# A change to a kernel

A Trainium2 kernel in Tile for eight cores. Each change is traced through the code before it is run; then its result is given, and at the end why.

## The inputs

From the reference program:

~~~python
kernel_name = 'mk_prb_d1_jaxref_r8_ce2649'
_drawn_inputs = setup_float32
def setup_float32(seed: int=0):
    np.random.seed(seed)
    _w = jnp.asarray
    def _L0_attn_setup():
        import jax, jax.numpy as jnp
        import numpy as np
        N_HEADS = 16
        D_HEAD = 128
        D_MODEL = 256
        MAXLEN = 256
        key = jax.random.key(0)
        ks = jax.random.split(key, 9)
        b, t = (2, 256)
        hd = N_HEADS * D_HEAD
        init = 0.02
        return {'x': jax.random.normal(ks[0], (b, t, D_MODEL), dtype=jnp.float32), 'Wq': jax.random.normal(ks[1], (D_MODEL, hd), dtype=jnp.float32) * init, 'bq': jnp.zeros((hd,), dtype=jnp.float32), 'Wk': jax.random.normal(ks[2], (D_MODEL, hd), dtype=jnp.float32) * init, 'bk': jnp.zeros((hd,), dtype=jnp.float32), 'Wv': jax.random.normal(ks[3], (D_MODEL, hd), dtype=jnp.float32) * init, 'bv': jnp.zeros((hd,), dtype=jnp.float32), 'Wo': jax.random.normal(ks[4], (hd, D_MODEL), dtype=jnp.float32) * init, 'bo': jnp.zeros((D_MODEL,), dtype=jnp.float32)}
    _L0_attn_in = _L0_attn_setup()
    def _L0_ffn_setup():
        import jax, jax.numpy as jnp
        import numpy as np
        DIM_IN = 256
        DIM_HIDDEN = 1024
        key = jax.random.key(0)
        k_x, k_g, k_u, k_d = jax.random.split(key, 4)
        s_in = 1.0 / np.sqrt(DIM_IN)
        s_hid = 1.0 / np.sqrt(DIM_HIDDEN)
        x = jax.random.normal(k_x, (4, 256, DIM_IN), dtype=jnp.float32)
        w_gate = jax.random.uniform(k_g, (DIM_HIDDEN, DIM_IN), jnp.float32, -s_in, s_in)
        w_up = jax.random.uniform(k_u, (DIM_HIDDEN, DIM_IN), jnp.float32, -s_in, s_in)
        w_down = jax.random.uniform(k_d, (DIM_IN, DIM_HIDDEN), jnp.float32, -s_hid, s_hid)
        return {'x': x, 'w_gate': w_gate, 'w_up': w_up, 'w_down': w_down}
    _L0_ffn_in = _L0_ffn_setup()
    _d = {'L0_attn_x': _L0_attn_in['x'], 'L0_attn_Wq': _L0_attn_in['Wq'], 'L0_attn_bq': _L0_attn_in['bq'], 'L0_attn_Wk': _L0_attn_in['Wk'], 'L0_attn_bk': _L0_attn_in['bk'], 'L0_attn_Wv': _L0_attn_in['Wv'], 'L0_attn_bv': _L0_attn_in['bv'], 'L0_attn_Wo': _L0_attn_in['Wo'], 'L0_attn_bo': _L0_attn_in['bo'], 'L0_ffn_w_gate': _L0_ffn_in['w_gate'], 'L0_ffn_w_up': _L0_ffn_in['w_up'], 'L0_ffn_w_down': _L0_ffn_in['w_down']}
    _x0 = _d['L0_attn_x']
    _d['L0_attn_x'] = jax.random.normal(jax.random.fold_in(jax.random.key(0), 1), (4, 1024, 256), dtype=_x0.dtype)
    del _x0
    return _d
def setup_float32(seed=0):
    import zlib
    import numpy as np
    out = dict(_drawn_inputs(seed))
    spreads = {'L0_attn_bq': (0.0, 0.8),
     'L0_attn_bk': (0.0, 0.8),
     'L0_attn_bv': (0.0, 0.1),
     'L0_attn_bo': (0.0, 0.1)}
    factors = {'L0_attn_Wq': 8.0, 'L0_attn_Wk': 8.0}
    for name, (base, spread) in spreads.items():
        noise = np.random.default_rng([zlib.crc32(name.encode()), seed]).standard_normal(out[name].shape)
        drawn = base * np.exp(spread * noise) if base else spread * noise
        out[name] = jnp.asarray(drawn.astype(out[name].dtype))
    for name, factor in factors.items():
        out[name] = (out[name] * factor).astype(out[name].dtype)
    return out
def setup_inputs():
    return {k: jnp.asarray(v).astype(jnp.bfloat16) for k, v in setup_float32(0).items()}
~~~

## The kernel

This version passes the check below.

~~~python
from concourse import bass, mybir
from concourse.libnrt import (
    PhysicalAddress,
    get_dma_mask_from_physical,
    logical_to_physical_core_id,
)
BF = mybir.dt.bfloat16
F32 = mybir.dt.float32
ACTF = mybir.ActivationFunctionType
ALU = mybir.AluOpType
AX = mybir.AxisListType
SCALE = 128.0 ** -0.5
EPS = 1e-5
I32 = mybir.dt.int32
RL_LO, RL_HI = 1e-30, 1e30
NSAFE = 8 * 128 * 64
def input_shard_spec():
    batch = ("core_a", "core_b")
    return {
        "L0_attn_x": (batch, None, None),
        "L0_attn_Wk": (None, "hbm"),
        "L0_attn_bk": ("hbm",),
        "L0_attn_Wv": (None, "hbm"),
        "L0_attn_bv": ("hbm",),
        "L0_attn_Wo": ("hbm", None),
        "L0_ffn_w_gate": ("hbm", None),
        "L0_ffn_w_up": ("hbm", None),
        "L0_ffn_w_down": (None, "hbm"),
    }
def kernel(tc, ins, outs):
    nc = tc.nc
    out = outs[0]
    x = ins["L0_attn_x"]
    import contextlib
    with contextlib.ExitStack() as es:
        const = es.enter_context(tc.sbuf_pool(name="const", bufs=1))
        work = es.enter_context(tc.sbuf_pool(name="work", bufs=3))
        ypool = es.enter_context(tc.sbuf_pool(name="ypool", bufs=4))
        ppool = es.enter_context(tc.sbuf_pool(name="ppool", bufs=3))
        psum = es.enter_context(tc.psum_pool(name="psum", bufs=8))
        def bank(dt=F32):
            return psum.tile([128, 512 if dt == F32 else 1024], dt, tag="bank", name="bank")
        xt = const.tile([128, 8, 256], BF, name="xt")
        xr = x[0, :, :].rearrange("(i p) c -> p i c", p=128)
        wv = const.tile([128, 2, 1024], BF, name="wv")
        wk = const.tile([128, 2, 1024], BF, name="wk")
        wq = const.tile([128, 2, 2048], BF, name="wq")
        wo = const.tile([128, 8, 256], BF, name="wo")
        bqk = const.tile([32, 128], BF, name="bqk")
        bob = const.tile([128, 256], BF, name="bob")
        bvb = const.tile([128, 1024], BF, name="bvb")
        r2 = lambda ap: ap[:, :].rearrange("(k p) n -> p k n", p=128)
        wvr, wkr, wqr = r2(ins["L0_attn_Wv"]), r2(ins["L0_attn_Wk"]), r2(ins["L0_attn_Wq"])
        nc.sync.dma_start(out=xt[:, 0:1, :], in_=xr[:, 0:1, :])
        nc.scalar.dma_start(out=xt[:, 1:2, :], in_=xr[:, 1:2, :])
        nc.sync.dma_start(out=wv[:, :, 0:512], in_=wvr[:, :, 0:512])
        nc.sync.dma_start(out=xt[:, 2:4, :], in_=xr[:, 2:4, :])
        nc.sync.dma_start(out=xt[:, 4:6, :], in_=xr[:, 4:6, :])
        nc.sync.dma_start(out=xt[:, 6:8, :], in_=xr[:, 6:8, :])
        nc.sync.dma_start(out=wv[:, :, 512:1024], in_=wvr[:, :, 512:1024])
        for nm, lo, hi in (("L0_attn_bq", 0, 16), ("L0_attn_bk", 16, 24), ("L0_attn_bv", 24, 32)):
            nc.gpsimd.dma_start(out=bqk[lo:hi, :], in_=ins[nm][:].rearrange("(j p) -> j p", p=128))
        nc.sync.dma_start(out=wq[:, :, 0:1024], in_=wqr[:, :, 0:1024])
        nc.sync.dma_start(out=wq[:, :, 1024:2048], in_=wqr[:, :, 1024:2048])
        nc.sync.dma_start(out=wk[:], in_=wkr)
        wgT = const.tile([128, 2, 512], BF, name="wgT")
        wuT = const.tile([128, 2, 512], BF, name="wuT")
        wdT0 = const.tile([128, 4, 256], BF, name="wdT0")
        for k in range(2):
            ks = slice(k * 128, (k + 1) * 128)
            nc.sync.dma_start_transpose(out=wgT[:, k, :], in_=ins["L0_ffn_w_gate"][:, ks])
            nc.sync.dma_start_transpose(out=wuT[:, k, :], in_=ins["L0_ffn_w_up"][:, ks])
        for k in range(4):
            nc.sync.dma_start_transpose(out=wdT0[:, k, :], in_=ins["L0_ffn_w_down"][:, k * 128:(k + 1) * 128])
        nc.sync.dma_start(out=wo[:], in_=r2(ins["L0_attn_Wo"]))
        nc.sync.dma_start(out=bob[:], in_=ins["L0_attn_bo"][:].partition_broadcast(128))
        nc.sync.dma_start(out=bvb[:], in_=ins["L0_attn_bv"][:].partition_broadcast(128))
        ident = const.tile([128, 128], BF, name="ident")
        nc.vector.memset(ident[:], 0.0)
        nc.gpsimd.affine_select(
            out=ident[:], in_=ident[:], pattern=[[-1, 128]], compare_op=ALU.not_equal,
            fill=1.0, base=0, channel_multiplier=1,
        )
        scr = const.tile([128, 512], BF, name="scr")
        nc.vector.memset(scr[:], 0.0)
        GR = [(4, 2), (6, 2), (0, 1), (1, 1), (2, 1), (3, 1)]
        NG = len(GR)
        CH = [(0, 0, 512), (1, 0, 512), (2, 0, 128), (2, 128, 128), (3, 0, 256), (4, 0, 128), (4, 128, 128), (5, 0, 128), (5, 128, 128)]
        NC = len(CH)
        S_FAR, S_SAFE, S_SAFE_SENT, S_SENT = range(NG, NG + 4)
        v = const.tile([128, 8, 8, 130], BF, name="v")
        nc.gpsimd.memset(v[:, :, :, 128:129], 1.0)
        recv = []
        for gi, (_, n) in enumerate(GR):
            grp = [(0, 7, gi)] if gi < NG - 1 else [(0, 3, gi), (4, 7, S_FAR)]
            recv.append([
                (r0, r1, const.tile([128, r1 - r0 + 1, n * 256], BF, name=f"recv{gi}_{r0}"), sm) for r0, r1, sm in grp
            ])
        allrecv = [t for grp in recv for _, _, t, _ in grp]
        st = const.tile([128, 8, 6], F32, name="st")
        mv = const.tile([128, 8, 2], F32, name="mv")
        rstd = const.tile([128, 8], F32, name="rstd")
        sd = const.tile([128, 8], F32, name="sd")
        eps = const.tile([128, 1], F32, name="eps")
        nc.vector.memset(eps[:], EPS)
        xnT = const.tile([128, 2, 1024], BF, name="xnT")
        xqT = const.tile([128, 2, 512], BF, name="xqT")
        bias = const.tile([128, 32], F32, name="bias")
        kT = const.tile([128, 8, 1024], BF, name="kT")
        qT = const.tile([128, 8, 64, 16], BF, name="qT")
        res = const.tile([128, 8, 256], F32, name="res")
        rl = const.tile([128, 2, 8, 4], F32, name="rl")
        oT = const.tile([128, 8, 1024], BF, name="oT")
        hT = const.tile([128, 4, 1024], BF, name="hT")
        wdT = const.tile([128, 4, 256], BF, name="wdT")
        flip = [0]
        NT = 4
        def evac(out_, in_, bias_=None, eng=None):
            if eng is None:
                flip[0] ^= 1
                eng = "act" if flip[0] else "dve"
            if eng == "act":
                if bias_ is None:
                    nc.scalar.activation(out=out_, in_=in_, func=ACTF.Copy)
                else:
                    nc.scalar.activation(out=out_, in_=in_, func=ACTF.Identity, bias=bias_)
            elif bias_ is None:
                nc.vector.tensor_copy(out=out_, in_=in_)
            else:
                nc.vector.tensor_scalar(out=out_, in0=in_, scalar1=bias_, scalar2=None, op0=ALU.add)
        def bn(i):
            nc.vector.bn_stats(out=st[:, i, :], in_=xt[:, i, :])
        def ln_sd(lo, n):
            for i in range(lo, lo + n):
                nc.vector.bn_aggr(out=mv[:, i, :], in_=st[:, i, :])
            nc.scalar.activation(out=sd[:, lo:lo + n], in_=mv[:, lo:lo + n, 1], func=ACTF.Sqrt, bias=eps[:])
        def ln_apply(lo, n):
            nc.vector.reciprocal(out=rstd[:, lo:lo + n], in_=sd[:, lo:lo + n])
            tp = bank(BF)
            xn = work.tile([128, 2, 256], BF, tag="xn", name="xn")
            for a in range(n):
                i = lo + a
                nc.vector.tensor_scalar(
                    out=xn[:, a, :], in0=xt[:, i, :], scalar1=mv[:, i, 0:1], scalar2=rstd[:, i:i + 1],
                    op0=ALU.subtract, op1=ALU.mult,
                )
            def f():
                for a in range(n):
                    for k in range(2):
                        o = k * 256 + a * 128
                        nc.tensor.transpose(tp[:, o:o + 128], xn[:, a, k * 128:(k + 1) * 128], ident[:])
                evac(
                    xnT[:, :, lo * 128:(lo + n) * 128],
                    tp[:, 0:512].rearrange("p (k t) -> p k t", k=2)[:, :, 0:n * 128], eng="act",
                )
            return f
        def proj_v(i, n):
            ps = bank()
            for k in range(2):
                nc.tensor.matmul(
                    ps[:], lhsT=xnT[:, k, i * 128:(i + 1) * 128], rhs=wv[:, k, n * 512:(n + 1) * 512],
                    start=k == 0, stop=k == 1,
                )
            return lambda eng: evac(
                v[:, i, 4 * n:4 * n + 4, 0:128], ps[:].rearrange("p (h d) -> p h d", h=4), eng=eng,
            )
        def proj_k(h, c, eng=None):
            ps = bank()
            for k in range(2):
                nc.tensor.matmul(
                    ps[:], lhsT=wk[:, k, h * 128:(h + 1) * 128], rhs=xnT[:, k, c * 512:(c + 1) * 512],
                    start=k == 0, stop=k == 1,
                )
            evac(kT[:, h, c * 512:(c + 1) * 512], ps[:], bias[:, 16 + h:17 + h], eng=eng)
        def proj_q(j):
            ps = bank()
            for k in range(2):
                nc.tensor.matmul(
                    ps[:], lhsT=wq[:, k, j * 128:(j + 1) * 128], rhs=xqT[:, k, :],
                    start=k == 0, stop=k == 1,
                )
            evac(qT[:, :, :, j], ps[:].rearrange("p (h t) -> p h t", h=8), bias[:, j:j + 1])
        def att_layout(tb):
            T0, nb = 512 * tb, 4 * tb
            groups = [[(i, T0, 512, 0)] for i in range(nb)]
            groups += [
                [(nb, T0, 512, 0)],
                [(nb + 1, T0 + 128, 384, 0), (nb + 3, T0 + 384, 128, 384)],
                [(nb + 2, T0 + 256, 256, 0)],
            ]
            loc = {}
            for gi, grp in enumerate(groups):
                for (i, t0, nn, c) in grp:
                    for tt in range(t0 // 128, (t0 + nn) // 128):
                        loc[(i, tt)] = (gi, c + tt * 128 - t0)
            return groups, loc
        def att_s(tb, h):
            qv = qT[:, h, :, :].rearrange("p t j -> p (t j)")
            groups, loc = att_layout(tb)
            p = ppool.tile([128, 7, 512], BF, tag="p", name="p")
            def unit(gi, grp):
                def f():
                    ps = bank()
                    n = 0
                    for (i, t0, nn, c) in grp:
                        nc.tensor.matmul(
                            ps[:, c:c + nn], lhsT=kT[:, h, i * 128:(i + 1) * 128], rhs=qv[:, t0:t0 + nn],
                            start=True, stop=True,
                        )
                        n = c + nn
                    nc.scalar.activation(out=p[:, gi, 0:n], in_=ps[:, 0:n], func=ACTF.Exp, scale=SCALE)
                    for (i, t0, nn, c) in grp:
                        if i >= 4 * tb:
                            nc.gpsimd.affine_select(
                                out=p[:, gi, c:c + 128], in_=p[:, gi, c:c + 128], pattern=[[1, 128]],
                                compare_op=ALU.is_ge, fill=0.0, base=0, channel_multiplier=-1,
                            )
                return f
            return p, [unit(gi, grp) for gi, grp in enumerate(groups)]
        def att_pv(tb, h, p):
            groups, loc = att_layout(tb)
            nb = 4 * tb
            state = {}
            def pv(half, a, lo, hi):
                def f():
                    if a == 0 and lo == 0:
                        state[half] = bank()
                    pov = state[half][:].rearrange("p (a b) -> p a b", a=2)
                    tt = nb + 2 * half + a
                    for i in range(lo, min(hi, tt + 1)):
                        gi, c = loc[(i, tt)]
                        nc.tensor.matmul(
                            pov[:, a, 0:129], lhsT=p[:, gi, c:c + 128], rhs=v[:, i, h, 0:129],
                            start=i == 0, stop=i == tt,
                        )
                    if a == 1 and hi > tt:
                        r = rl[:, tb, h, 2 * half:2 * half + 2]
                        nc.vector.reciprocal(out=r, in_=pov[:, :, 128])
                        if not by_dma:
                            on = work.tile([128, 2, 128], BF, tag="on", name="on")
                        else:
                            if half == 0:
                                state["on4"] = work.tile([128, 4, 128], BF, tag="on4", name="on4")
                            on = state["on4"][:, 2 * half:2 * half + 2, :]
                        for aa in range(2):
                            nc.vector.scalar_tensor_tensor(
                                out=on[:, aa, :], in0=pov[:, aa, 0:128], scalar=r[:, aa:aa + 1],
                                in1=bvb[:, h * 128:(h + 1) * 128], op0=ALU.mult, op1=ALU.add,
                            )
                        if by_dma and half:
                            nc.sync.dma_start_transpose(
                                out=oT[:, h, 512 * tb:512 * tb + 512].rearrange("p (a t) -> p a t", a=4),
                                in_=state["on4"][:].rearrange("p a d -> p (a d)"),
                            )
                        state["on", half] = on
                return f
            def tr(half):
                def f():
                    on = state["on", half]
                    tp = bank(BF)
                    for a in range(2):
                        nc.tensor.transpose(tp[:, a * 128:(a + 1) * 128], on[:, a, :], ident[:])
                    t0 = 512 * tb + 256 * half
                    evac(oT[:, h, t0:t0 + 256], tp[:, 0:256], eng="act")
                return f
            by_dma = tb or h < NT
            if tb:
                us = [pv(0, 0, 0, 99), pv(0, 1, 0, 99), pv(1, 0, 0, 4), pv(1, 0, 4, 99),
                      pv(1, 1, 0, 4), pv(1, 1, 4, 99)]
            else:
                us = [lambda: (pv(0, 0, 0, 99)(), pv(0, 1, 0, 99)()),
                      lambda: (pv(1, 0, 0, 99)(), pv(1, 1, 0, 99)())]
            return (us, []) if by_dma else (us + [tr(0)], [tr(1)])
        def wdtr():
            nc.vector.tensor_scalar(out=wdT[:], in0=wdT0[:], scalar1=0.5, scalar2=None, op0=ALU.mult)
        def ffn(kk, c):
            st_ = {}
            def one(w, key):
                ps = bank()
                st_[key] = ps
                for k in range(2):
                    nc.tensor.matmul(
                        ps[:], lhsT=w[:, k, kk * 128:(kk + 1) * 128], rhs=xnT[:, k, c * 512:(c + 1) * 512],
                        start=k == 0, stop=k == 1,
                    )
            def f1():
                one(wgT, "g")
                th = work.tile([128, 512], F32, tag="th", name="th")
                nc.scalar.activation(out=th[:], in_=st_["g"][:], func=ACTF.Tanh, scale=0.5)
                t1 = work.tile([128, 512], F32, tag="t1", name="t1")
                st_["t1"] = t1
                nc.vector.scalar_tensor_tensor(
                    out=t1[:], in0=th[:], scalar=1.0, in1=st_["g"][:], op0=ALU.add, op1=ALU.mult,
                )
            def f2():
                one(wuT, "u")
                nc.vector.tensor_tensor(
                    out=hT[:, kk, c * 512:(c + 1) * 512], in0=st_["t1"][:], in1=st_["u"][:], op=ALU.mult,
                )
            return [f1, f2]
        def out_proj(gi, i, c0=0, cn=256):
            tt = GR[gi][0] + i
            cs = slice(c0, c0 + cn)
            o = i * 256 + c0
            st_ = {}
            def f1():
                st_["ps"] = bank()
                for kk in range(4):
                    nc.tensor.matmul(
                        st_["ps"][:, 0:cn], lhsT=hT[:, kk, tt * 128:(tt + 1) * 128], rhs=wdT[:, kk, cs],
                        start=kk == 0, stop=False,
                    )
            def f2(lo, hi):
                def f():
                    ps = st_["ps"]
                    for h in range(lo, hi):
                        nc.tensor.matmul(
                            ps[:, 0:cn], lhsT=oT[:, h, tt * 128:(tt + 1) * 128], rhs=wo[:, h, cs],
                            start=False, stop=h == 7,
                        )
                    if hi == 8:
                        nc.vector.scalar_tensor_tensor(
                            out=recv[gi][0][2][:, 0, o:o + cn], in0=res[:, tt, cs], scalar=0.5, in1=ps[:, 0:cn],
                            op0=ALU.mult, op1=ALU.add,
                        )
                return f
            return [f1, f2(0, 4), f2(4, 8)]
        def exchange(tcc, sends, first=0, local=None, drain=None):
            for arm in tc.SwitchCoreId([mybir.EngineType.Pool], n=512):
                lg = arm.logical
                rank = lg % 8
                node_lg0 = lg - rank
                phys = [
                    logical_to_physical_core_id((node_lg0 + r) % 128, arm.node_id_4 & 1, trn_type="TRN2")
                    for r in range(8)
                ]
                pa = PhysicalAddress.from_phys(phys[0])
                ne = [bin(get_dma_mask_from_physical(p, phys[0])).count("1") for p in phys]
                if rank:
                    mask = get_dma_mask_from_physical(arm.pa.phys, phys[0])
                    for c in sends:
                        gi, c0, cn = CH[c]
                        r0, t, sm = next((r0, t, sm) for r0, r1, t, sm in recv[gi] if r0 <= rank <= r1)
                        tcc.remote_dma_fused([
                            bass.RemoteDMATransfer(
                                dma_engine_mask=mask,
                                srcs=[recv[gi][0][2][:, 0, c0:c0 + cn]],
                                dsts=[bass.Dst(
                                    t[:, rank - r0, c0:c0 + cn], rid=pa.rid, pnc=pa.pnc, write_sem=tcc.sems[sm].sem,
                                )],
                                alu_op=bass.HOSTGEN_ALU_COPY,
                            )
                        ], **({"local_sem": tcc.sems[local]} if local else {}))
                    if drain:
                        tcc.wait_inc(
                            tcc.sems[local], len(drain) * ne[rank], block_collective=True,
                            acquire_for_writing=[recv[CH[c][0]][0][2][:, 0, :] for c in drain],
                        )
                else:
                    if first in sends:
                        tcc.wait_entry_barrier(synchronizes=[t[:] for t in allrecv])
                    for c in sends:
                        gi = CH[c][0]
                        mine = [d for d in range(NC) if CH[d][0] == gi]
                        if c != mine[-1]:
                            continue
                        for r0, r1, t, sm in recv[gi]:
                            tcc.wait_inc(
                                tcc.sems[sm], len(mine) * sum(ne[max(r0, 1):r1 + 1]), acquire=[t[:, int(r0 == 0):, :]],
                            )
        def finish(*parts, eng=nc.sync):
            st_ = []
            for gi, i in parts:
                tt = GR[gi][0] + i
                sl = slice(i * 256, (i + 1) * 256)
                ys = ypool.tile([128, 4, 256], BF, tag="ys", name="ys")
                od = out[:, tt * 128:(tt + 1) * 128, :].rearrange("b p m -> p b m")
                for r0, r1, t, _ in recv[gi]:
                    b0, b1 = r0 // 2, (r1 + 1) // 2
                    rv = t[:, :, sl].rearrange("p (b two) m -> p b two m", two=2)
                    nc.vector.tensor_tensor(out=ys[:, b0:b1, :], in0=rv[:, :, 0, :], in1=rv[:, :, 1, :], op=ALU.add)
                    st_.append((od[:, b0:b1, :], ys[:, b0:b1, :]))
            for arm in tc.SwitchCoreId([eng.engine], n=512):
                if arm.logical % 8 == 0:
                    for o_, i_ in st_:
                        eng.dma_start(out=o_, in_=i_)
        safe_bf = const.tile([128, 1], BF, name="safe_bf")
        safe_one = const.tile([1, 1], F32, name="safe_one")
        safe_all = const.tile([1, 8, 1], F32, name="safe_all")
        safe_sum = const.tile([1, 1], F32, name="safe_sum")
        safe_int = const.tile([1, 1], I32, name="safe_int")
        safe_ps = []
        def count_safe():
            a = work.tile([128, 64], F32, tag="sa", name="sa")
            rlf = rl[:].rearrange("p a b c -> p (a b c)")
            nc.vector.tensor_scalar(out=a[:], in0=rlf, scalar1=RL_HI, scalar2=None, op0=ALU.is_lt)
            nc.vector.scalar_tensor_tensor(
                out=a[:], in0=rlf, scalar=RL_LO, in1=a[:], op0=ALU.is_gt, op1=ALU.mult,
            )
            cnt = work.tile([128, 1], F32, tag="sc", name="sc")
            nc.vector.tensor_reduce(out=cnt[:], in_=a[:], op=ALU.add, axis=AX.X)
            nc.vector.tensor_copy(out=safe_bf[:], in_=cnt[:])
        def safe_to_sbuf():
            ps = bank()
            nc.tensor.matmul(ps[0:1, 0:1], lhsT=safe_bf[:], rhs=v[:, 0, 0, 128:129], start=True, stop=True)
            nc.vector.tensor_copy(out=safe_one[:], in_=ps[0:1, 0:1])
        def weave(main, other):
            done = 0
            for k, u in enumerate(main):
                u()
                want = (k + 1) * len(other) // len(main)
                while done < want:
                    other[done]()
                    done += 1
        ET = mybir.EngineType
        with tc.manual_schedule(engines={ET.PE, ET.DVE, ET.Activation, ET.Pool, ET.SP}):
            warm = bank()
            for n in [512] * 7 + [320]:
                nc.tensor.matmul(warm[:, 0:n], lhsT=scr[:, 0:128], rhs=scr[:, 0:n], start=True, stop=True)
            bn(0)
            ln_sd(0, 1)
            bn(1)
            ln_sd(1, 1)
            t0 = ln_apply(0, 1)
            t1 = ln_apply(1, 1)
            t0()
            bn(2)
            ln_sd(2, 1)
            t1()
            bn(3)
            ln_sd(3, 1)
            t2 = ln_apply(2, 1)
            m00 = proj_v(0, 0)
            m10 = proj_v(1, 0)
            t3 = ln_apply(3, 1)
            m01 = proj_v(0, 1)
            t2()
            m11 = proj_v(1, 1)
            bn(4)
            bn(5)
            ln_sd(4, 2)
            t3()
            m00("act")
            m10("act")
            t4 = ln_apply(4, 2)
            m20 = proj_v(2, 0)
            bn(6)
            bn(7)
            m30 = proj_v(3, 0)
            t4()
            ln_sd(6, 2)
            m01("dve")
            m20("act")
            m21 = proj_v(2, 1)
            m31 = proj_v(3, 1)
            m30("act")
            m40 = proj_v(4, 0)
            t6 = ln_apply(6, 2)
            m40("act")
            m50 = proj_v(5, 0)
            t6()
            m50("act")
            m11("dve")
            m21("dve")
            m41 = proj_v(4, 1)
            m51 = proj_v(5, 1)
            pid = nc.vector.partition_id()
            g = nc.vector.snap(pid % 2)
            nc.vector.tensor_copy(out=xqT[:], in_=xnT[:, :, bass.ds(g * 512, 512)])
            m31("dve")
            m41("act")
            m60 = proj_v(6, 0)
            m51("dve")
            m60("act")
            proj_v(7, 0)("dve")
            tp = bank(BF)
            nc.tensor.transpose(tp[:, 0:32], bqk[:], ident[0:32, 0:32])
            nc.vector.tensor_copy(out=bias[:], in_=tp[:, 0:32])
            for j in range(16):
                proj_q(j)
            proj_k(0, 0)
            proj_k(0, 1)
            proj_v(6, 1)("dve")
            for t in allrecv:
                nc.gpsimd.memset(t[:].bitcast(F32), 0.0)
            steps = [(1, h) for h in range(8)] + [(0, h) for h in range(8)]
            fill = {s: [] for s in range(17)}
            K = lambda h, c, eng: lambda: proj_k(h, c, eng)
            ku = [K(h, c, "dve" if h < 3 else None) for h in range(1, 8) for c in range(2)]
            for s, k in enumerate((3, 2, 2, 2, 2, 2, 1)):
                fill[s] += ku[:k]
                del ku[:k]
            fill[0] += [lambda: proj_v(7, 1)("dve")]
            fill[1].append(wdtr)
            fu = [u for n in range(8) for u in ffn(n % 4, 1 - n // 4)]
            for n, k in zip(range(1, 10), (2, 2, 2, 2, 2, 2, 1, 2, 1)):
                fill[n] += fu[:k]
                del fu[:k]
            o4 = [u for gi in range(2) for i in range(2) for u in out_proj(gi, i)]
            for n, k in zip(range(10, 15), (3, 2, 3, 2, 2)):
                fill[n] += o4[:k]
                del o4[:k]
            tail = {c: out_proj(CH[c][0], 0, CH[c][1], CH[c][2]) for c in range(2, NC)}
            def radd(i):
                return lambda: nc.vector.tensor_tensor(out=res[:, i, :], in0=xt[:, i, :], in1=bob[:], op=ALU.add)
            for i in range(8):
                fill[1 + i].append(radd(i))
            with contextlib.ExitStack() as ces:
                pend, tr_now, tr_next = [], [], []
                def mix(a, b):
                    r, done = [], 0
                    for k, u in enumerate(a):
                        r.append(u)
                        want = (k + 1) * len(b) // len(a)
                        r += b[done:want]
                        done = want
                    return r if a else list(b)
                for s, (tb, h) in enumerate(steps):
                    p, su = att_s(tb, h)
                    oth = mix(pend, fill[s])
                    weave(su, oth[:2] + tr_now + oth[2:])
                    tr_now = tr_next
                    us, lt = att_pv(tb, h, p)
                    pend, tr_next = us, lt
                    if s == NT + 9:
                        tcc = ces.enter_context(tc.collective(
                            replica_groups=[list(range(8))], shared_outs=[t[:] for t in allrecv] + [safe_all[:]],
                            sems=NG + 4,
                        ))
                    elif s == 14:
                        exchange(tcc, [0, 1])
                for u in tail[2][:1] + pend[:1] + tr_now + tail[2][1:2] + pend[1:] + tail[4][:1] + tail[3][:1] + tail[5][:1] + tr_next:
                    u()
                finish((0, 0))
                tail[2][2]()
                exchange(tcc, [2], local=S_SENT)
                count_safe()
                for u in tail[3][1:]:
                    u()
                exchange(tcc, [3], local=S_SENT)
                finish((0, 1))
                for u in tail[4][1:]:
                    u()
                safe_to_sbuf()
                exchange(tcc, [4], local=S_SENT)
                ninc = tcc.remote_dma_broadcast_einops(
                    safe_all[:], safe_one[:], remote_sem=tcc.sems[S_SAFE], repeat="R p f -> S p R f",
                    local_sem=tcc.sems[S_SAFE_SENT],
                )
                finish((1, 0))
                finish((1, 1))
                for u in tail[5][1:]:
                    u()
                exchange(tcc, [5], local=S_SENT)
                for u in tail[6]:
                    u()
                exchange(tcc, [6], local=S_SENT)
                finish((2, 0))
                for u in tail[7]:
                    u()
                exchange(tcc, [7], local=S_SENT)
                tcc.wait_inc(tcc.sems[S_SAFE], ninc, acquire=[safe_all[:]])
                finish((3, 0))
                for u in tail[8]:
                    u()
                nc.vector.tensor_reduce(out=safe_sum[:], in_=safe_all[:, :, 0], op=ALU.add, axis=AX.X)
                nc.vector.tensor_copy(out=safe_int[:], in_=safe_sum[:])
                exchange(tcc, [8], local=S_SENT, drain=list(range(2, NC)))
                tcc.wait_inc(
                    tcc.sems[S_SAFE_SENT], nc.gpsimd.remote_dma_broadcast_local_sem_inc,
                    acquire_for_writing=[safe_one[:]], block_collective=True,
                )
                finish((4, 0), (5, 0))
        total = nc.values_load(
            safe_int[0:1, 0:1], min_val=0, max_val=NSAFE,
        )
        with tc.If(total < NSAFE):
            with tc.For_i(0, 8, 1) as h:
                ph = ppool.tile([128, 7, 512], BF, tag="p", name="p")
                qh = ph[:, 0:2, :].rearrange("p a b -> p (a b)")
                kh = ph[:, 2:4, :].rearrange("p a b -> p (a b)")
                vh = ph[:, 4:7, :].rearrange("p a b -> p (a b)")[:, 0:8 * 129].rearrange("p (i d) -> p i d", i=8)
                bh = work.tile([128, 1], F32, tag="bh", name="bh")
                oh = ypool.tile([128, 4, 256], BF, tag="ys", name="ys")
                ohv = oh[:].rearrange("p b m -> p (b m)")
                nc.vector.tensor_copy(out=qh, in_=qT[:, bass.ds(h, 1), :, :].rearrange("p h t j -> p (h t j)"))
                nc.vector.tensor_copy(out=kh, in_=kT[:, bass.ds(h, 1), :].rearrange("p h t -> p (h t)"))
                nc.vector.tensor_copy(out=vh, in_=v[:, :, bass.ds(h, 1), 0:129].rearrange("p i h d -> p i (h d)"))
                nc.vector.tensor_copy(out=bh[:], in_=bias[:, bass.ds(h + 24, 1)])
                for tt in range(8):
                    ns = (tt + 1) * 128
                    pa = ppool.tile([128, 7, 512], BF, tag="p", name="p")
                    pb = ppool.tile([128, 7, 512], BF, tag="p", name="p")
                    sc = pa[:, 0:4, :].rearrange("p a b -> p (a b)").bitcast(F32)
                    pe = pa[:, 4:6, :].rearrange("p a b -> p (a b)")
                    pt = pb[:, 0:2, :].rearrange("p a b -> p (a b)")
                    for lo in range(0, ns, 512):
                        n = min(512, ns - lo)
                        ps = bank()
                        nc.tensor.matmul(
                            ps[:, 0:n], lhsT=qh[:, tt * 128:ns], rhs=kh[:, lo:lo + n], start=True, stop=True,
                        )
                        nc.vector.tensor_copy(out=sc[:, lo:lo + n], in_=ps[:, 0:n])
                    nc.gpsimd.affine_select(
                        out=sc[:, tt * 128:ns], in_=sc[:, tt * 128:ns], pattern=[[-1, 128]],
                        compare_op=ALU.is_ge, fill=-3e38, base=0, channel_multiplier=1,
                    )
                    mx = work.tile([128, 2], F32, tag="mx", name="mx")
                    nc.vector.tensor_reduce(out=mx[:, 0:1], in_=sc[:, 0:ns], op=ALU.max, axis=AX.X)
                    nc.vector.tensor_scalar(
                        out=mx[:, 1:2], in0=mx[:, 0:1], scalar1=-SCALE, scalar2=None, op0=ALU.mult,
                    )
                    nc.scalar.activation(
                        out=pe[:, 0:ns], in_=sc[:, 0:ns], func=ACTF.Exp, scale=SCALE, bias=mx[:, 1:2],
                    )
                    tp = bank(BF)
                    for i in range(tt + 1):
                        nc.tensor.transpose(tp[:, i * 128:(i + 1) * 128], pe[:, i * 128:(i + 1) * 128], ident[:])
                    nc.vector.tensor_copy(out=pt[:, 0:ns], in_=tp[:, 0:ns])
                    po = bank()
                    for i in range(tt + 1):
                        nc.tensor.matmul(
                            po[:, 0:129], lhsT=pt[:, i * 128:(i + 1) * 128], rhs=vh[:, i, 0:129],
                            start=i == 0, stop=i == tt,
                        )
                    r = work.tile([128, 1], F32, tag="r1", name="r1")
                    nc.vector.reciprocal(out=r[:], in_=po[:, 128:129])
                    on = work.tile([128, 128], BF, tag="on1", name="on1")
                    nc.vector.tensor_scalar(out=on[:], in0=po[:, 0:128], scalar1=r[:], scalar2=None, op0=ALU.mult)
                    to = bank(BF)
                    nc.tensor.transpose(to[:, 0:128], on[:], ident[:])
                    evac(ohv[:, tt * 128:ns], to[:, 0:128], bh[:], eng="dve")
                nc.vector.tensor_copy(out=oT[:, bass.ds(h, 1), :].rearrange("p h t -> p (h t)"), in_=ohv[:])
            qf = qT[:].rearrange("p h t j -> p h (t j)")
            with tc.For_i(0, 8, 1) as tt:
                lt = ppool.tile([128, 7, 512], BF, tag="p", name="p")
                lv = lt[:, 0:3, :].rearrange("p a b -> p (a b)").rearrange("p (k t) -> p k t", k=12)
                nc.vector.tensor_copy(out=lv[:, 0:4, :], in_=hT[:, :, bass.ds(tt * 128, 128)])
                nc.vector.tensor_copy(out=lv[:, 4:12, :], in_=oT[:, :, bass.ds(tt * 128, 128)])
                ps = bank()
                for k in range(12):
                    nc.tensor.matmul(
                        ps[:, 0:256], lhsT=lv[:, k, :], rhs=wdT[:, k, :] if k < 4 else wo[:, k - 4, :],
                        start=k == 0, stop=k == 11,
                    )
                nc.vector.scalar_tensor_tensor(
                    out=qf[:, bass.ds(tt, 1), 0:256].rearrange("p a m -> p (a m)"),
                    in0=res[:, bass.ds(tt, 1), :].rearrange("p a m -> p (a m)"), scalar=0.5, in1=ps[:, 0:256],
                    op0=ALU.mult, op1=ALU.add,
                )
            for gi, (lo, n) in enumerate(GR):
                nc.vector.tensor_copy(
                    out=recv[gi][0][2][:, 0, :].rearrange("p (n m) -> p n m", n=n), in_=qf[:, lo:lo + n, 0:256],
                )
            with tc.collective(
                replica_groups=[list(range(8))], shared_outs=[t[:] for t in allrecv], sems=NG + 1
            ) as tcc:
                for gi in range(NG):
                    exchange(tcc, [c for c in range(NC) if CH[c][0] == gi])
                    finish(*[(gi, i) for i in range(GR[gi][1])], eng=nc.gpsimd)
~~~

## The check

Each version is built for the chip and then run in the instruction-level simulator with its race detector on. The run must end, and the outputs must be finite and agree with the reference within bounds. A version can fail by a data race, a semaphore race, a deadlock, NaN or inf, wrong values, a read of memory that it has not written, or a refusal by the build. The simulator fills memory that was never written with NaN and refuses most reads of bytes that still belong to an earlier tile. Tile gives a tile its slot at its first write; tiles of one tag take their slots in the order in which the code first writes them, while other ready work may be reordered; a deadlock over slots is found when the kernel is built. The race detector takes semaphore waits and drains, with what follows from them, as order. Queue order serves between TensorE's matmuls and transposes, except in the row-tile case below; on another engine it does not order a compute instruction's write after an earlier compute instruction's read, whatever the distance. It also counts as data races, when nothing orders them, two engines on one PSUM bank and 32-partition quadrant, reads included; two matmuls from different row tiles of one tiling mode into one bank and quadrant; and two Pool instructions in which different Q7 cores both read or both write the same 16 partitions, the cores being counted from each operand's start partition. A wait on an engine's compute instruction covers its earlier compute instructions. Most reads of SBUF or PSUM bytes last written under another tensor's name are refused, padding included.

## Change 1, to the kernel above

~~~diff
--- before.py
+++ after.py
@@ -369,41 +369,41 @@
                                 tcc.sems[sm], len(mine) * sum(ne[max(r0, 1):r1 + 1]), acquire=[t[:, int(r0 == 0):, :]],
                             )
         def finish(*parts, eng=nc.sync):
-            st_ = []
-            for gi, i in parts:
-                tt = GR[gi][0] + i
-                sl = slice(i * 256, (i + 1) * 256)
-                ys = ypool.tile([128, 4, 256], BF, tag="ys", name="ys")
-                od = out[:, tt * 128:(tt + 1) * 128, :].rearrange("b p m -> p b m")
-                for r0, r1, t, _ in recv[gi]:
-                    b0, b1 = r0 // 2, (r1 + 1) // 2
-                    rv = t[:, :, sl].rearrange("p (b two) m -> p b two m", two=2)
-                    nc.vector.tensor_tensor(out=ys[:, b0:b1, :], in0=rv[:, :, 0, :], in1=rv[:, :, 1, :], op=ALU.add)
-                    st_.append((od[:, b0:b1, :], ys[:, b0:b1, :]))
-            for arm in tc.SwitchCoreId([eng.engine], n=512):
+            for arm in tc.SwitchCoreId([mybir.EngineType.DVE, eng.engine], n=512):
                 if arm.logical % 8 == 0:
-                    for o_, i_ in st_:
-                        eng.dma_start(out=o_, in_=i_)
+                    for gi, i in parts:
+                        tt = GR[gi][0] + i
+                        sl = slice(i * 256, (i + 1) * 256)
+                        ys = ypool.tile([128, 4, 256], BF, tag="ys", name="ys")
+                        od = out[:, tt * 128:(tt + 1) * 128, :].rearrange("b p m -> p b m")
+                        for r0, r1, t, _ in recv[gi]:
+                            b0, b1 = r0 // 2, (r1 + 1) // 2
+                            rv = t[:, :, sl].rearrange("p (b two) m -> p b two m", two=2)
+                            nc.vector.tensor_tensor(
+                                out=ys[:, b0:b1, :], in0=rv[:, :, 0, :], in1=rv[:, :, 1, :], op=ALU.add,
+                            )
+                            eng.dma_start(out=od[:, b0:b1, :], in_=ys[:, b0:b1, :])
         safe_bf = const.tile([128, 1], BF, name="safe_bf")
         safe_one = const.tile([1, 1], F32, name="safe_one")
         safe_all = const.tile([1, 8, 1], F32, name="safe_all")
+        safe_j = const.tile([1, 8], F32, name="safe_j")
         safe_sum = const.tile([1, 1], F32, name="safe_sum")
         safe_int = const.tile([1, 1], I32, name="safe_int")
         safe_ps = []
         def count_safe():
             a = work.tile([128, 64], F32, tag="sa", name="sa")
             rlf = rl[:].rearrange("p a b c -> p (a b c)")
-            nc.vector.tensor_scalar(out=a[:], in0=rlf, scalar1=RL_HI, scalar2=None, op0=ALU.is_lt)
-            nc.vector.scalar_tensor_tensor(
+            nc.gpsimd.tensor_scalar(out=a[:], in0=rlf, scalar1=RL_HI, scalar2=None, op0=ALU.is_lt)
+            nc.gpsimd.scalar_tensor_tensor(
                 out=a[:], in0=rlf, scalar=RL_LO, in1=a[:], op0=ALU.is_gt, op1=ALU.mult,
             )
             cnt = work.tile([128, 1], F32, tag="sc", name="sc")
-            nc.vector.tensor_reduce(out=cnt[:], in_=a[:], op=ALU.add, axis=AX.X)
-            nc.vector.tensor_copy(out=safe_bf[:], in_=cnt[:])
+            nc.gpsimd.tensor_reduce(out=cnt[:], in_=a[:], op=ALU.add, axis=AX.X)
+            nc.gpsimd.tensor_copy(out=safe_bf[:], in_=cnt[:])
         def safe_to_sbuf():
             ps = bank()
             nc.tensor.matmul(ps[0:1, 0:1], lhsT=safe_bf[:], rhs=v[:, 0, 0, 128:129], start=True, stop=True)
-            nc.vector.tensor_copy(out=safe_one[:], in_=ps[0:1, 0:1])
+            nc.scalar.activation(out=safe_one[:], in_=ps[0:1, 0:1], func=ACTF.Copy)
         def weave(main, other):
             done = 0
             for k, u in enumerate(main):
@@ -532,9 +532,9 @@
                 for u in tail[2][:1] + pend[:1] + tr_now + tail[2][1:2] + pend[1:] + tail[4][:1] + tail[3][:1] + tail[5][:1] + tr_next:
                     u()
                 finish((0, 0))
+                count_safe()
                 tail[2][2]()
                 exchange(tcc, [2], local=S_SENT)
-                count_safe()
                 for u in tail[3][1:]:
                     u()
                 exchange(tcc, [3], local=S_SENT)
@@ -548,10 +548,10 @@
                     local_sem=tcc.sems[S_SAFE_SENT],
                 )
                 finish((1, 0))
-                finish((1, 1))
                 for u in tail[5][1:]:
                     u()
                 exchange(tcc, [5], local=S_SENT)
+                finish((1, 1))
                 for u in tail[6]:
                     u()
                 exchange(tcc, [6], local=S_SENT)
@@ -560,16 +560,16 @@
                     u()
                 exchange(tcc, [7], local=S_SENT)
                 tcc.wait_inc(tcc.sems[S_SAFE], ninc, acquire=[safe_all[:]])
-                finish((3, 0))
                 for u in tail[8]:
                     u()
-                nc.vector.tensor_reduce(out=safe_sum[:], in_=safe_all[:, :, 0], op=ALU.add, axis=AX.X)
-                nc.vector.tensor_copy(out=safe_int[:], in_=safe_sum[:])
+                nc.scalar.activation(out=safe_j[:], in_=safe_all[:, :, 0], func=ACTF.Copy, accum_out=safe_sum[:])
+                nc.scalar.activation(out=safe_int[:], in_=safe_sum[:], func=ACTF.Copy)
                 exchange(tcc, [8], local=S_SENT, drain=list(range(2, NC)))
                 tcc.wait_inc(
                     tcc.sems[S_SAFE_SENT], nc.gpsimd.remote_dma_broadcast_local_sem_inc,
                     acquire_for_writing=[safe_one[:]], block_collective=True,
                 )
+                finish((3, 0))
                 finish((4, 0), (5, 0))
         total = nc.values_load(
             safe_int[0:1, 0:1], min_val=0, max_val=NSAFE,
~~~

### Trace

1. Hunks in order.
 - `finish`: the DVE add and the `ys` allocation move inside `SwitchCoreId([DVE, eng.engine])`, rank 0 arms only. Touches tag "ys" (4 slots), `recv`, `out`.
 - New `safe_j`, [1, 8] F32, 32 bytes per partition.
 - `count_safe`: four instructions go from DVE to Pool (`a`, `cnt`, `safe_bf`, reading `rl`).
 - `safe_to_sbuf`: the PSUM evacuation to `safe_one` goes from DVE to ACT.
 - `count_safe()` moves ahead of `tail[2][2]()` and exchange [2].
 - `finish((1, 1))` moves after exchange [5]. `finish((3, 0))` moves after the drain waits.
 - The sum of `safe_all` and the cast to `safe_int` go from DVE to ACT, with `accum_out=safe_sum[:]`.

2. Which chunk completes which group? CH[0] is group 0, CH[1] group 1, CH[2..3] group 2, CH[4] group 3, CH[5..6] group 4, CH[7..8] group 5. `finish((1, 1))` needs exchange [1], done at s = 14, so after exchange [5] is still late enough. `finish((3, 0))` needs exchange [4], and now comes after exchange [8]. `finish((4, 0), (5, 0))` follows it. No finish moves ahead of its wait. Rank 0's `acquire=[t[:, int(r0 == 0):, :]]` covers the received parts, and part 0 is its own DVE `out_proj` result. The order of data holds.

3. Do other ranks lose an ordering because DVE no longer reads `recv` there? On rank 3, `recv[gi][0][2][:, 0, :]` is only the send buffer, written by `scalar_tensor_tensor` in `out_proj` and read by `remote_dma_fused`. The removed DVE add only read it. The fallback's later overwrite is guarded by the drain of chunks 2 to 8 with `acquire_for_writing`; chunks 0 and 1 were sent without `local` and are unaffected by the diff. Nothing relied on the removed reads for order.

4. Slots of "ys" in the switch. The first finish writes one tile, the next (0,1), (1,0), (1,1), then (2,0), (3,0), then two tiles for (4,0),(5,0). On one rank 0 core that is eight tiles over four slots; a later tile can reuse a slot once the store of the earlier tile that held it is done. That store is issued by SP right after the add in the same arm, and depends on nothing later. The last finish writes two tiles in each rank 0 arm, and the tag has four slots. Group 5 has two parts, b 0:2 and 2:4, of one `ys`; each DMA now follows its own add and reads only the half just written. No partly unwritten tile is read.

5. Could the allocation inside mutually exclusive arms tie a slot to an arm that is not taken? With many rank 0 arms traced, a tile in a later arm could take a slot released in an earlier arm. The stores were already conditional in the old form, so increments that happen only in rank 0 arms are already reconciled for SP. Tiles are also allocated inside control flow in the passing fallback (`ph`, `pa`, `work.tile` inside `tc.If` and `For_i`). How the arms' slot states join is not printed. The printed lines show no cycle: within an arm the only chain is DVE add, then its store, then release. This remains a residual risk rather than a finding.

6. Pool operands in `count_safe`. `rl` is [128, 2, 8, 4] F32 in SBUF, flattened to 64; `a` is [128, 64]; `cnt` [128, 1]; `safe_bf` [128, 1]. None is in PSUM, which GpSimd cannot touch according to the Trainium skill's PSUM page. The reduction is along X, the free dimension, in F32. The skill steers this reduction to VectorE for speed and gives no ban on Pool; the four builders on `nc.gpsimd` are otherwise not documented there. The count is at most 64, exact in bf16. All operands start at partition 0 and span 128, so each Q7 core touches only its own 16 partitions. The in-place `in1=a` to `out=a` is elementwise, same address. Dependencies between the four go through tiles, so Tile places their waits.

7. Is `rl` complete when Pool reads it? Its last writes are the `reciprocal` in `pv(1, 1, ...)` for (tb 0, h 7), issued from `pend[1:]` before `finish((0, 0))`. All 64 columns are written: 2 tb, 8 h, two halves of 2. Pool now reads `rl` behind those DVE writes under a Tile wait. The move ahead of `tail[2][2]` does not overtake any of them.

8. Can Pool's earlier place in the queue block? Pool waits there only on DVE reciprocals. DVE reaches those before `finish((0, 0))`, and that finish waits on Pool's exchange [0, 1], issued at s = 14, already ahead. No cycle. On rank 0 Pool's wait for remote chunk 2 needs rank r's send, which needs r's Pool to pass the same `count_safe`; that is local work. Other ranks' DVE no longer waits on the received parts in `finish`.

9. `safe_to_sbuf`: the matmul waits for Pool's `safe_bf`; `v[:, 0, 0, 128:129]` was set to 1.0 by memset. ACT reads PSUM [0:1, 0:1] and writes F32 `safe_one`, legal for ScalarE. The bank tile is first written in code order and freed by that ACT copy, which waits only on the matmul. The broadcast reads `safe_one` after it, on a data edge.

10. ACT sum. `safe_all[:, :, 0]` is [1, 8] F32, after `wait_inc(tcc.sems[S_SAFE], ninc, acquire=[safe_all[:]])`. `safe_j` [1, 8] matches and is a write-only scratch. The Trainium skill's page on ScalarE activation tables says the accumulator output adds fp32 results along the free dimension. The value is 8 × 8192 = 65536, exact, equal to NSAFE. Is a stale read of `safe_sum` by the next Copy possible? The skill warns of a same-engine accumulator output read stale without a semaphore; Tile tracks the `accum_out` tile as a write and waits. The Copy to int32 of 65536.0 is exact under any rounding. `values_load` then reads a written `safe_int`.

11. Space grows by 32 bytes per partition plus padding; small.

12. Weighing. Dataflow, shapes and waits close. The riskiest new access is the DVE write of `ys` inside the switch arms; it closes on the arm's own chain of add and `eng.dma_start`, with tile allocation under control flow already in the fallback. Second is a refusal of a Pool builder, which no printed rule supports. The forecast is a pass, with the arm bookkeeping as the main doubt.

Verdict before the run: it passes the check (chance of passing: 66 in 100).

### Result

The version was refused by the build.

~~~text
ValueError: I-2748: Engine Pool is invalid for TensorScalarPtr instruction. Must be DVE. A scalar_tensor_tensor runs only on the Vector engine (DVE), and the compiler refuses the program. Use nc.vector.scalar_tensor_tensor
~~~

## Why change 1 failed

Another version passed the same check. Against the failing version:

~~~diff
--- before.py
+++ after.py
@@ -393,13 +393,12 @@
         def count_safe():
             a = work.tile([128, 64], F32, tag="sa", name="sa")
             rlf = rl[:].rearrange("p a b c -> p (a b c)")
-            nc.gpsimd.tensor_scalar(out=a[:], in0=rlf, scalar1=RL_HI, scalar2=None, op0=ALU.is_lt)
-            nc.gpsimd.scalar_tensor_tensor(
-                out=a[:], in0=rlf, scalar=RL_LO, in1=a[:], op0=ALU.is_gt, op1=ALU.mult,
+            cnt = work.tile([128, 1], F32, tag="sc", name="sc")
+            nc.vector.tensor_scalar(out=a[:], in0=rlf, scalar1=RL_HI, scalar2=None, op0=ALU.is_lt)
+            nc.vector.scalar_tensor_tensor(
+                out=a[:], in0=rlf, scalar=RL_LO, in1=a[:], op0=ALU.is_gt, op1=ALU.mult, accum_out=cnt[:],
             )
-            cnt = work.tile([128, 1], F32, tag="sc", name="sc")
-            nc.gpsimd.tensor_reduce(out=cnt[:], in_=a[:], op=ALU.add, axis=AX.X)
-            nc.gpsimd.tensor_copy(out=safe_bf[:], in_=cnt[:])
+            nc.scalar.activation(out=safe_bf[:], in_=cnt[:], func=ACTF.Copy)
         def safe_to_sbuf():
             ps = bank()
             nc.tensor.matmul(ps[0:1, 0:1], lhsT=safe_bf[:], rhs=v[:, 0, 0, 128:129], start=True, stop=True)
~~~

The build stops at one instruction that the change put on Pool in `count_safe`: `nc.gpsimd.scalar_tensor_tensor(out=a[:], in0=rlf, scalar=RL_LO, in1=a[:], op0=ALU.is_gt, op1=ALU.mult,)`. The message names it a TensorScalarPtr instruction, says that engine Pool is invalid for it and that it must be DVE. The deciding rule, that a `scalar_tensor_tensor` runs only on the Vector engine, comes from the message. Data, counts and order play no part. In the kernel before the change the same line stood on `nc.vector`, which is what kept it legal.

The hunk of the passing version puts `tensor_scalar` and `scalar_tensor_tensor` back on `nc.vector`, which removes the refused instruction and so cures the fault. It also folds the sum into `accum_out=cnt[:]`, dropping the Pool `tensor_reduce`, and moves the copy into `safe_bf` to `nc.scalar.activation`. Whether the build would also have refused the other three Pool instructions was not run: the message names only this one.

On a chip. The build refuses this version, so no program exists and nothing reaches a chip.

The trace in hindsight. Step 6 went wrong. It reached the right lines and checked memory, shapes, partitions and Q7 cores, but on the builders it said only that the four "on `nc.gpsimd` are otherwise not documented there", and closed on the absence of a ban. That remark was also too broad, since `tensor_copy` is a documented Pool operation. Step 12 named "a refusal of a Pool builder" second and set it aside because "no printed rule supports" it. What was assumed is that each Vector builder also exists for Pool. The printed code gave a warning: every other `scalar_tensor_tensor` in the kernel, in `att_pv`, `ffn`, `out_proj` and the fallback, is called on `nc.vector`, and compute on `nc.gpsimd` is only `affine_select` and `memset`.

Step 8 has rank 0's Pool wait for chunk 2, but that `wait_inc` has no `block_collective=True`, so it executes nothing and holds no engine.

To carry over. When a change moves compute from `nc.vector` to `nc.gpsimd`, check each instruction's engine separately from its operands' memory; a `scalar_tensor_tensor` must stay on the Vector engine.
